# A change to a kernel

A Trainium2 kernel in Tile for eight cores. Each change is traced through the code before it is run; then its result is given, and at the end why.

## The inputs

From the reference program:

~~~python
kernel_name = 'mk_adaln_d1_jaxref_r8_cde214'
_drawn_inputs = setup_float32
def setup_float32(seed: int=0):
    np.random.seed(seed)
    _w = jnp.asarray
    def _L0_attn_setup():
        import math
        import jax, jax.numpy as jnp
        import numpy as np
        N_HEADS = 16
        D_EMBED = 128
        key = jax.random.key(0)
        ks = jax.random.split(key, 5)
        b, l, d = (2, 256, D_EMBED)
        return {'x': jax.random.normal(ks[0], (b, l, d), dtype=jnp.float32), 'w_in': jax.random.normal(ks[1], (3 * d, d), dtype=jnp.float32) * 0.02, 'b_in': jax.random.normal(ks[2], (3 * d,), dtype=jnp.float32) * 0.02, 'w_out': jax.random.normal(ks[3], (d, d), dtype=jnp.float32) * 0.02, 'b_out': jax.random.normal(ks[4], (d,), dtype=jnp.float32) * 0.02}
    _L0_attn_in = _L0_attn_setup()
    def _L0_ffn_setup():
        import jax, jax.numpy as jnp
        import numpy as np
        B, S, D, E, F = (2, 256, 128, 14, 256)
        key = jax.random.key(0)
        k = jax.random.split(key, 4)
        h = jax.random.normal(k[0], (B, S, D), dtype=jnp.float32)
        router_w = jax.random.normal(k[1], (D, E), dtype=jnp.float32) * 0.02
        w1 = jax.random.uniform(k[2], (E, D, F), dtype=jnp.float32, minval=-1.0, maxval=1.0) * float(np.sqrt(6.0 / D))
        w2 = jax.random.uniform(k[3], (E, F, D), dtype=jnp.float32, minval=-1.0, maxval=1.0) * float(np.sqrt(6.0 / F))
        b1 = jnp.zeros((E, F), dtype=jnp.float32)
        b2 = jnp.zeros((E, D), dtype=jnp.float32)
        return {'h': h, 'router_w': router_w, 'w1': w1, 'b1': b1, 'w2': w2, 'b2': b2}
    _L0_ffn_in = _L0_ffn_setup()
    _L0_c = _w((lambda *s: np.random.randn(*s).astype(np.float32) * 0.05)(32, 128))
    _L0_wmod = _w((lambda *s: np.random.randn(*s).astype(np.float32) * 0.05)(128, 6 * 128) * 128 ** (-0.5))
    _d = {'L0_attn_x': _L0_attn_in['x'], 'L0_attn_w_in': _L0_attn_in['w_in'], 'L0_attn_b_in': _L0_attn_in['b_in'], 'L0_attn_w_out': _L0_attn_in['w_out'], 'L0_attn_b_out': _L0_attn_in['b_out'], 'L0_ffn_router_w': _L0_ffn_in['router_w'], 'L0_ffn_w1': _L0_ffn_in['w1'], 'L0_ffn_b1': _L0_ffn_in['b1'], 'L0_ffn_w2': _L0_ffn_in['w2'], 'L0_ffn_b2': _L0_ffn_in['b2'], 'L0_c': _L0_c, 'L0_wmod': _L0_wmod}
    _x0 = _d['L0_attn_x']
    _d['L0_attn_x'] = jax.random.normal(jax.random.fold_in(jax.random.key(0), 1), (32, 256, 128), dtype=_x0.dtype)
    del _x0
    return _d
def setup_float32(seed=0):
    import zlib
    import numpy as np
    out = dict(_drawn_inputs(seed))
    spreads = {'L0_ffn_b1': (0.0, 2.0), 'L0_ffn_b2': (0.0, 2.0)}
    factors = {'L0_attn_w_in': 4.175, 'L0_attn_b_in': 8.0, 'L0_attn_w_out': 4.152, 'L0_attn_b_out': 8.0}
    for name, (base, spread) in spreads.items():
        noise = np.random.default_rng([zlib.crc32(name.encode()), seed]).standard_normal(out[name].shape)
        drawn = base * np.exp(spread * noise) if base else spread * noise
        out[name] = jnp.asarray(drawn.astype(out[name].dtype))
    for name, factor in factors.items():
        out[name] = (out[name] * factor).astype(out[name].dtype)
    return out
def setup_inputs():
    return {k: jnp.asarray(v).astype(jnp.bfloat16) for k, v in setup_float32(0).items()}
~~~

## The kernel

This version passes the check below. Lines that stand in the diff are not repeated here, as marked.

~~~python
# ... lines 1 to 4 stand in the diff
I32 = mybir.dt.int32
ALU = mybir.AluOpType
ACT = mybir.ActivationFunctionType
AX = mybir.AxisListType
ET = mybir.EngineType
NB = 4
E = 14
CAP = 48
S = E * CAP
KP = 112
KT = S // KP
W2 = 2 * CAP
CH = [(0, 5), (5, 10), (10, 14)]
# ... lines 18 to 40 stand in the diff
    return {"L0_attn_x": (cores, None, None), "L0_c": (cores, None)}
def kernel(tc, ins, outs):
    nc = tc.nc
    V, A, P, T = nc.vector, nc.scalar, nc.gpsimd, nc.tensor
    out = outs[0]
    x_d, c_d, wmod_d = ins["L0_attn_x"], ins["L0_c"], ins["L0_wmod"]
    w_in_d, b_in_d = ins["L0_attn_w_in"], ins["L0_attn_b_in"]
    w_out_d, b_out_d = ins["L0_attn_w_out"], ins["L0_attn_b_out"]
    rw_d, w1_d, b1_d = ins["L0_ffn_router_w"], ins["L0_ffn_w1"], ins["L0_ffn_b1"]
    w2_d, b2_d = ins["L0_ffn_w2"], ins["L0_ffn_b2"]
    with (
        tc.sbuf_pool(name="const", bufs=1) as cp,
        tc.psum_pool(name="banks", bufs=1) as pp,
    ):
        phys = [pp.tile([128, 512], F32, name=f"bank{i}") for i in range(8)]
        made = [0]
        def bank(dt=F32):
            p = phys[BANKS[made[0]] if made[0] < len(BANKS) else made[0] % 7]
            made[0] += 1
            return p[:] if dt == F32 else p[:].bitcast(dt)
        def sb(shape, dt, name):
            return cp.tile(shape, dt, name=name)
# ... lines 63 to 70 stand in the diff
        wout = sb([128, 128], BF16, "wout")
        win = sb([128, 3, 128], BF16, "win")
        binc = sb([128, 3], BF16, "binc")
        bout = sb([128, 1], BF16, "bout")
        rw = sb([128, E], BF16, "rw")
        w1 = sb([128, E, 128, 2], BF16, "w1")
        w2 = sb([128, E, 2, 128], BF16, "w2")
        b1 = sb([128, 256], BF16, "b1")
        b2 = sb([E, 128], BF16, "b2")
        def load_x(h):
            nc.sync.dma_start(
                out=x_sb[:, 2 * h : 2 * h + 2, :].rearrange("p b (j d) -> p b j d", j=2),
                in_=x_d[2 * h : 2 * h + 2].rearrange("b (p j) d -> p b j d", j=2),
            )
        nc.sync.dma_start(out=ct[:], in_=c_d[:, :].rearrange("b d -> d b"))
        load_x(0)
        nc.sync.dma_start(out=wmod[:], in_=wmod_d[:, :])
        nc.sync.dma_start(out=wout[:], in_=w_out_d[:, :])
        nc.sync.dma_start(out=win[:], in_=w_in_d[:, :].rearrange("(k p) d -> p k d", p=128))
        load_x(1)
        nc.sync.dma_start(out=binc[:], in_=b_in_d[:].rearrange("(k p) -> p k", p=128))
        nc.sync.dma_start(out=bout[:], in_=b_out_d[:].rearrange("(p o) -> p o", o=1))
        nc.sync.dma_start(out=rw[:], in_=rw_d[:, :])
        V.memset(b1[:], 0.0)
        nc.sync.dma_start(out=b1[0:E], in_=b1_d[:, :])
        nc.sync.dma_start(out=b2[:], in_=b2_d[:, :])
        for lo, hi in CH:
            nc.sync.dma_start(
                out=w1[:, lo:hi].rearrange("d e f i -> d e (f i)"), in_=w1_d[lo:hi].rearrange("e d f -> d e f"))
            nc.sync.dma_start(
                out=w2[:, lo:hi].rearrange("f e i d -> f e (i d)"),
                in_=w2_d[lo:hi].rearrange("e (f i) d -> f e (i d)", i=2))
# ... lines 103 to 109 stand in the diff
        cen = sb([128, 128], F32, "cen")
        pick = sb([128, 3, 16, 8], BF16, "pick")
        rwf = sb([128, E], F32, "rwf")
        desc = sb([128, E], F32, "desc")
        base = sb([1, E], BF16, "base")
        upper = sb([128, 128], BF16, "upper")
        iota_s = sb([128, S], FP16, "iota_s")
        iota_p = sb([128, KT], F32, "iota_p")
        op(V=lambda: V.memset(ones[:], 1.0))
        op(V=lambda: V.memset(onesf[:], 1.0))
        op(V=lambda: V.memset(eps[:], 1e-5))
        op(A=lambda: A.activation(warm[:, 0:1], onesf[:, 0:1], ACT.Tanh))
        def diagonal(t, src):
            return P.affine_select(t[:], src[:], [[1, 128]], ALU.is_equal, 0.0, base=0, channel_multiplier=-1)
        op(P=lambda: diagonal(ident, ones))
        for k in range(3):
            op(P=lambda k=k: P.affine_select(
                pick[:, k], ones[:].rearrange("p (h i) -> p h i", h=16),
                [[24, 16], [1, 8]], ALU.is_equal, 0.0, base=16 - 128 * k, channel_multiplier=-1))
        op(P=lambda: diagonal(identf, onesf))
        op(P=lambda: P.tensor_scalar(cen[:], identf[:], -1.0 / 128, None, ALU.add))
        op(P=lambda: P.tensor_copy(rwf[:], rw[:]))
        def iota(t, step, n, first, chan):
            return P.iota(t[:], [[step, n]], base=first, channel_multiplier=chan, allow_small_or_imprecise_dtypes=True)
        op(P=lambda: iota(desc, -1, E, E, 0))
        op(P=lambda: iota(base, CAP, E, 0, 0))
        op(P=lambda: P.affine_select(upper[:], ones[:], [[1, 128]], ALU.is_gt, 0.0, base=0, channel_multiplier=-1))
        op(P=lambda: iota(iota_s, 1, S, 0, 0))
        op(P=lambda: iota(iota_p, KP, KT, 0, 1))
        op(P=lambda: P.tensor_copy(identh[:], identf[:]))
        SA, CA1, SB, CB1 = range(4)
        th = sb([128, NB], F32, "th")
        hilo = sb([128, 2, NB], BF16, "hilo")
        sc = sb([128, NB], F32, "sc")
        op(A=lambda: A.activation(th[:], ct[:], ACT.Tanh, scale=0.5))
        op(A=lambda: A.activation(warm[:, 1:2], onesf[:, 0:1], ACT.Sqrt))
        op(V=lambda: V.scalar_tensor_tensor(hilo[:, 0, :], th[:], 1.0, ct[:], ALU.add, ALU.mult))
        op(V=lambda: V.scalar_tensor_tensor(sc[:], th[:], 1.0, ct[:], ALU.add, ALU.mult))
        op(V=lambda: V.tensor_tensor(hilo[:, 1, :], sc[:], hilo[:, 0, :], ALU.subtract))
        pm = [bank(), bank()]
        def mod_matmul(n, blk):
            o = pm[n > 1][:, n * NB : (n + 1) * NB]
            lhs = wmod[:, blk * 128 : (blk + 1) * 128]
            return [T.matmul(o, lhs, hilo[:, i, :], start=(i == 0), stop=(i == 1)) for i in range(2)]
        op(T=lambda: mod_matmul(0, 2) + mod_matmul(1, 5))
        op(T=lambda: mod_matmul(2, 0) + mod_matmul(3, 1) + mod_matmul(4, 3) + mod_matmul(5, 4))
        g2 = pm[0][:, 0 : 2 * NB]
        sgn = sb([128, 2 * NB], F32, "sgn")
        mag = sb([128, 2 * NB], F32, "mag")
        hg = sb([128, 2 * NB], F32, "hg")
        gb = sb([128, NB], F32, "gb")
        mod = sb([128, 4, NB], F32, "mod")
        op(V=lambda: V.tensor_scalar(sgn[:], g2, 0.0, 0.5, ALU.is_ge, ALU.subtract))
        op(V=lambda: V.tensor_tensor(mag[:], g2, sgn[:], ALU.mult))
        op(V=lambda: V.scalar_tensor_tensor(hg[:], mag[:], 0.25, sgn[:], ALU.max, ALU.mult))
        op(V=lambda: V.tensor_scalar(mod[:].rearrange("p k b -> p (k b)"), pm[1][:, 2 * NB : 6 * NB], 0.5, None,
                                     ALU.mult))
        op(V=lambda: V.tensor_scalar(mod[:, 1:4:2], mod[:, 1:4:2], 1.0, None, ALU.add))
        op(V=lambda: V.tensor_scalar(gb[:], hg[:, NB : 2 * NB], 2.0, None, ALU.mult))
        wot = sb([128, 128], BF16, "wot")
        wv = sb([128, 129], BF16, "wv")
# ... lines 171 to 185 stand in the diff
                               start=(k == 0), stop=False) for k in range(3)])
        op(T=lambda: [T.matmul(pv[:, 128:129], pick[:, k].rearrange("p h i -> p (h i)"), binc[:, k : k + 1],
                               start=False, stop=(k == 2)) for k in range(3)])
        copy(wv[:], pv[:, 0:129])
        op(T=lambda: [T.matmul(pgg[:, 0:129], wot[:], wv[:], start=True, stop=True)])
# ... lines 191 to 199 stand in the diff
                pe[:, 0:256], gmat[:], diag[:, 2 * h : 2 * h + 2].rearrange("p b d -> p (b d)"),
# ... lines 201 to 216 stand in the diff
        op(V=lambda: V.tensor_tensor(b2g[:], pb2[:, 0:E].unsqueeze(1).broadcast_to([128, NB, E]),
                                     gb[:].unsqueeze(2).broadcast_to([128, NB, E]), ALU.mult))
        x1 = sb([128, NB * 2, 128], F32, "x1")
        xn2b = sb([128, NB * 2, 128], BF16, "xn2b")
        slots = sb([128, NB * 2], F32, "slots")
# ... lines 222 to 228 stand in the diff
            for t in range(4):
                op(V=lambda t=t: V.bn_stats(st[:, t], src(t)))
            for t in range(4):
                op(V=lambda t=t: V.bn_aggr(mv[:, t], st[:, t]))
            op(A=lambda: A.activation(r[:], mv[:, :, 1], ACT.Sqrt, bias=eps[:]))
            op(V=lambda: V.reciprocal(r[:], r[:]))
            op(V=lambda: V.scalar_tensor_tensor(nm[:], mv[:, :, 0], -1.0, r[:], ALU.mult, ALU.mult))
            return r, nm
        def attention(h):
# ... lines 238 to 280 stand in the diff
            mask = sb([128, 4, E], BF16, f"mask{h}")
            mx, slh = sb([128, 4], F32, f"mx{h}"), sb([128, 4], FP16, f"slh{h}")
            cols = slice(4 * h, 4 * h + 4)
# ... lines 284 to 290 stand in the diff
            op(V=lambda: V.scalar_tensor_tensor(eq[:], d[:], 0.0, dsc, ALU.is_ge, ALU.mult))
            op(V=lambda: V.tensor_reduce(m2[:, cols], eq[:], AX.X, ALU.max))
            op(V=lambda: V.tensor_tensor(mask[:], dsc, m2[:, cols].unsqueeze(2).broadcast_to([128, 4, E]),
                                         ALU.is_equal))
            pr = bank()[:, 0 : 4 * E].rearrange("p (t e) -> p t e", e=E)
            op(T=lambda: [T.matmul(pr, ones[0:1, :], base[:].unsqueeze(1).broadcast_to([1, 4, E]),
                                   start=True, stop=False)])
            op(T=lambda: [T.matmul(pr, upper[:], mask[:], start=False, stop=False),
                          T.matmul(pr[:, 1:4:2], ones[:], mask[:, 0:4:2], start=False, stop=True)])
            op(T=lambda: [T.matmul(pcnt[:, (2 * h) * E : (2 * h + 2) * E].rearrange("p (g e) -> p g e", g=2),
# ... lines 301 to 414 stand in the diff
                    V.tensor_scalar(lowm[:], q[:], float(S), MISS, ALU.is_lt, ALU.mult)
# ... lines 416 to 428 stand in the diff
                for step in steps:
                    if step == "W":
                        T.matmul(phys[7][:, 0:256], ones[:], onesf[:].bitcast(BF16), start=True, stop=True)
                    else:
                        ops[int(step[:-1])][step[-1]]()
        plan = PLAN.split()
        cut = plan.index("X")
        issue(plan[:cut])
        overflow()
        issue(plan[cut + 1 :])
        with tc.collective(replica_groups=[list(range(8))], shared_outs=[t[:] for t in every], sems=NB) as cc:
            for b in range(NB):
                inc = cc.remote_dma_broadcast_einops(
                    every[b][:], x2[b][:], remote_sem=cc.sems[b], repeat="R p f -> S p R f")
                cc.wait_inc(cc.sems[b], inc, acquire=[every[b][:]])
        ov = out.rearrange("(r b) (p j) d -> b p r (j d)", b=NB, j=2)
        for b in range(NB):
            nc.sync.dma_start(out=ov[b], in_=every[b][:])
~~~

## The check

Each version is built for the chip and then run in the instruction-level simulator with its race detector on. The run must end, and the outputs must be finite and agree with the reference within bounds. A version can fail by a data race, a semaphore race, a deadlock, NaN or inf, wrong values, a read of memory that it has not written, or a refusal by the build. The simulator fills memory that was never written with NaN and refuses most reads of bytes that still belong to an earlier tile. Tile gives a tile its slot at its first write; tiles of one tag take their slots in the order in which the code first writes them, while other ready work may be reordered; a deadlock over slots is found when the kernel is built.

## Change 1, to the kernel above

~~~diff
--- before.py
+++ after.py
@@ -1,4 +1,4 @@
-from concourse import mybir
+from concourse import bass, mybir
 F32 = mybir.dt.float32
 BF16 = mybir.dt.bfloat16
 FP16 = mybir.dt.float16
@@ -18,23 +18,24 @@
 MISS = 8192.0
 ROUNDS = -(-256 // CAP)
 PLAN = """
-0V 2V 1V W W W 7P W 18A 5P W W 8P W 6P W W 4P 9P 59V 57T 3A 17A 60V 14P 20V 19V 56T 62V 21V 61V 22T 13P 66V 63V
-23T 65V 16P 64V 24V 32T 12P 67A 25V 11P 27V 15P 86V 80T 68V 28V 90V 69V 33T 84V 81T 10P 71A 70V 131T 30T W 88V
-83V W 72A W 26V W 48V W 40V 34A 42V 73A 74T 43V W 87V 31A 49V 41V 77T 75A 85V 35T W W 78V W 36A 89V 37V 44T 29V
-91A 38V 46T 39V 45A 58T 92V 47A 82T 93V 76T 96V 95A 94V 79T 104A 97V 50T 109V 106A 98T 110V 101T 113V 111V 51A
-52T 99A 108V 105T 115V 114V 112V 102A 107T 116A 53A 123A 117V 100T 118V 124V 103T 119A 125V 147V 54T 170T 143A W
-126V W 148V 145A 127V 144T 152V 150V 120A 128V 154V 151V 122A 146T 129V 55V 130V 121A 149V 132T 133T 162A W 153V
-134V W W 135V W 155A W 188V W 156V 190V 189T 194V 191T 163V 136V 196V 195T 137A 192A 164V 193V 197T 182T 165V
-198A 138V W 157V 166V W 159V 199A 206T 160V 158A 167V 139V 222T 207A 168V 213T 140V 176A 169V 141V 223A 177V
-171T 172T 142V 215T 214A 178V 173V 183A 220T 179V 174V 186V 208T 216A 243V 249V 221A 244T 245V 209A 250T 251V
-203V 246T 161A 187V 202V 217T 247A 248V 252T 219V 224T 254A 218V 210T 225V 253A 226V 277T 212V 261T 278A 200V
-270T 205V 262A 204V 263T 175V 211V 271A 180V 184T 201V 264A 227T 181V 235T 185A 275T 236A 265T 258V X 276A 267V
-228A 259V 237T 266V 229T 279T 256V 230A 260V 268T 238V 281V 231T 269A 280V 233T 255V 232V 272T 234V 257V 239T
-273V 241T 274V 282T 240V 284T 242V 290T 285A 283V 292T 291V 293A 286T 288T 287V 294T 289V 296T 295V 297V
+1V 0V 2V 198V W 199V W W 4P W 11P 18A 13P W 7P W W 6P W 5P W 8P 70V 64T 3A 17A 12P 71V 14P 74V 117T 20V 75V 65T
+68V 19V 9P 69V 30T 21V 72V 182T 73V 23T 66V 16P 76A 32T 15P 31V 27V 77V 129T 133V 78V 28V 33T 137V 10P 22T 82A
+81V 130T 80P 24V W 134V 34A 25V 79P 131A 48V 35T 26V 89T 136V W 41P 138V 36A 135V 85T 90A 140V 40P W 37V 139V
+86V 50T 49P 141A 44T 38V 43P 29V 61T 53A 142V 67T 55V 45A 42P 143V W 54V 144V 147A 87T 145P 56V 91T 39V 46T 62V
+132T 57V 105A 146P 94V 150T 47A 93V 148T 149T 98V 104A 151V 154T 95V 155A 83T 96V 152T 99V 84T 97V 100V 58T 169A
+158V 51T 159V 59A 101A 162V 60V 156T 52A 163V 102V 88T 160V 170A 153T 92T 161V 157T W 110V W 164V W 165V 111V W
+103V 166A W 112V W 106A 107P W 167V W 113V W 175V 109P W 114V W 176V W 115V 108P W 177V 116V 178V 168V 118T 119T
+179V W 173P 120V W 180V W 63A 172A 121V W 181V 200V 122P 174A 183T 184T 194T 202V 123A 201T 185V 188A 206V 195A
+203T 186V 171V 255P 207T 187V 253V 204A 196T 208V 254T 205A 259V 209T 261V 197A 212V 260T 211V 210A 262T 270P
+256T 267V 268V 227T 189V 257A 215V 217V 232T 228A 265V 269P 220T 124V 190V 258A 225T 125V 233A 264V 234T 221A
+218T 266P 226A 126V 191V 127V 192V 235A 285T 128V 193V 219A 229T 286A 236T 214P 231V 263A 222T 230V 237V 280T
+224V 271T 216P 223V 281A 273T 238V 272A 239T 274A 287T 241V 213P 275T 240V 288A 246T 277V 289T 276V 248A 278T
+247V 291V 242T 290V 279A 243T X 245V 244V 282T 249T 283V 250T 284V 292T 251V 299T 252V 294A 293V W 300V 301A
+295T 296T 302T 297V 303T 298V 304V 305V
 """
 BANKS = [
-    2, 3, 6, 4, 6, 4, 6, 6, 0, 0, 1, 0, 4, 2, 3, 4, 0, 5, 4, 6, 5, 4, 5, 1, 4, 3, 4, 6, 5, 1, 4, 6, 3, 3, 0, 0, 0,
-    5, 6, 5, 0, 4, 1, 4, 1, 1, 1, 0, 1, 6, 1, 6, 0, 0, 1, 1,
+    5, 5, 3, 6, 6, 5, 6, 6, 6, 0, 2, 0, 2, 2, 5, 2, 1, 3, 2, 2, 6, 5, 4, 1, 1, 5, 2, 4, 3, 3, 6, 5, 4, 4, 4, 3, 0,
+    0, 0, 0, 0, 2, 6, 0, 2, 5, 4, 3, 3, 2, 2, 0, 5, 4, 4, 4, 4, 0, 0,
 ]
 def input_shard_spec():
     cores = ("core_a", "core_b", "hbm")
@@ -63,8 +64,6 @@
         ops = []
         def op(**variants):
             ops.append(variants)
-        def now(**variants):
-            next(iter(variants.values()))()
         ct = sb([128, NB], BF16, "ct")
         x_sb = sb([128, NB, 256], BF16, "x_sb")
         wmod = sb([128, 768], BF16, "wmod")
@@ -103,7 +102,7 @@
         ones = sb([128, 128], BF16, "ones")
         onesf = sb([128, 128], F32, "onesf")
         eps = sb([128, 1], F32, "eps")
-        warm = sb([128, 2], F32, "warm")
+        warm = sb([128, 3], F32, "warm")
         ident = sb([128, 128], BF16, "ident")
         identf = sb([128, 128], F32, "identf")
         identh = sb([128, 128], FP16, "identh")
@@ -171,15 +170,21 @@
         gmat = sb([128, 128], BF16, "gmat")
         kcol = sb([128, 1], F32, "kcol")
         kcolb = sb([128, 1], BF16, "kcolb")
-        ccol = sb([128, NB], F32, "ccol")
+        kcoll = sb([128, 1], BF16, "kcoll")
         diag = sb([128, NB, 128], BF16, "diag")
         wb = sb([128, NB, 128], BF16, "wb")
         pwt, pv, pgg = bank(BF16), bank(), bank()
         def copy(dst, src):
             op(A=lambda: A.copy(dst, src), V=lambda: V.tensor_copy(dst, src))
+        def both(fn):
+            op(V=lambda: fn(V), P=lambda: fn(P))
         def affine(dst, src, scale, bias):
             op(A=lambda: A.activation(dst, src, ACT.Identity, bias=bias, scale=scale),
                V=lambda: V.tensor_scalar(dst, src, scale, bias, ALU.mult, ALU.add))
+        def affine3(dst, src, scale, bias):
+            op(A=lambda: A.activation(dst, src, ACT.Identity, bias=bias, scale=scale),
+               V=lambda: V.tensor_scalar(dst, src, scale, bias, ALU.mult, ALU.add),
+               P=lambda: P.tensor_scalar(dst, src, scale, bias, ALU.mult, ALU.add))
         op(T=lambda: [T.transpose(pwt[:, 0:128], wout[:], ident[:])])
         copy(wot[:], pwt[:, 0:128])
         op(T=lambda: [T.matmul(pv[:, 0:128], pick[:, k].rearrange("p h i -> p (h i)"), win[:, k, :],
@@ -191,9 +196,9 @@
         copy(gmat[:], pgg[:, 0:128])
         op(V=lambda: V.tensor_tensor(kcol[:], pgg[:, 128:129], bout[:], ALU.add))
         op(V=lambda: V.tensor_copy(kcolb[:], kcol[:]))
-        op(V=lambda: V.tensor_scalar(ccol[:], hg[:, 0:NB], kcol[:], 2.0, ALU.mult, ALU.mult))
+        op(V=lambda: V.tensor_tensor(kcoll[:], kcol[:], kcolb[:], ALU.subtract))
         for b in range(NB):
-            op(V=lambda b=b: V.tensor_scalar(diag[:, b], ident[:], hg[:, b : b + 1], 2.0, ALU.mult, ALU.mult))
+            both(lambda e, b=b: e.tensor_scalar(diag[:, b], ident[:], hg[:, b : b + 1], 2.0, ALU.mult, ALU.mult))
         for h in range(2):
             pe = bank()
             op(T=lambda h=h, pe=pe: [T.matmul(
@@ -201,16 +206,29 @@
                 start=True, stop=True)])
             copy(wb[:, 2 * h : 2 * h + 2].rearrange("p b d -> p (b d)"), pe[:, 0:256])
         rwb = sb([128, 2, NB, E], F32, "rwb")
-        rwc = sb([128, 2, NB, E], F32, "rwc")
+        rwt = sb([128, NB, E], F32, "rwt")
+        gr = sb([128, NB, E], F32, "gr")
+        rc2, gr2, wr2 = (sb([128, 2, NB, E], BF16, n) for n in ("rc2", "gr2", "wr2"))
         for k, row in enumerate((CB1, SB)):
-            op(V=lambda k=k, row=row: V.tensor_tensor(
+            both(lambda e, k=k, row=row: e.tensor_tensor(
                 rwb[:, k], rwf[:].unsqueeze(1).broadcast_to([128, NB, E]),
                 mod[:, row].unsqueeze(2).broadcast_to([128, NB, E]), ALU.mult))
-        prw = bank()
-        for k, m in enumerate((cen, onesf)):
-            op(T=lambda k=k, m=m: [T.matmul(prw[:, k * NB * E : (k + 1) * NB * E], m[:],
-                                            rwb[:, k].rearrange("p b e -> p (b e)"), start=True, stop=True)])
-            copy(rwc[:, k].rearrange("p b e -> p (b e)"), prw[:, k * NB * E : (k + 1) * NB * E])
+        prw, prt, pwr = bank()[:, 0 : NB * E], bank()[:, 0 : NB * E], bank()[:, 0 : NB * E]
+        def be(ap):
+            return ap.rearrange("p b e -> p (b e)")
+        op(T=lambda: [T.matmul(prw, cen[:], be(rwb[:, 0]), start=True, stop=True)])
+        op(T=lambda: [T.matmul(prt, onesf[:], be(rwb[:, 1]), start=True, stop=True)])
+        copy(be(rwt[:]), prt)
+        copy(be(rc2[:, 0]), prw)
+        op(V=lambda: V.tensor_tensor(be(rc2[:, 1]), prw, be(rc2[:, 0]), ALU.subtract))
+        ga2 = hg[:, 0:NB].unsqueeze(2).broadcast_to([128, NB, E])
+        prw3 = prw.rearrange("p (b e) -> p b e", e=E)
+        op(V=lambda: V.scalar_tensor_tensor(gr[:], prw3, 2.0, ga2, ALU.mult, ALU.mult))
+        copy(gr2[:, 0], gr[:])
+        op(V=lambda: V.tensor_tensor(gr2[:, 1], gr[:], gr2[:, 0], ALU.subtract))
+        op(T=lambda: [T.matmul(pwr, gmat[:], be(gr2[:, k]), start=(k == 0), stop=(k == 1)) for k in range(2)])
+        copy(be(wr2[:, 0]), pwr)
+        op(V=lambda: V.tensor_tensor(be(wr2[:, 1]), pwr, be(wr2[:, 0]), ALU.subtract))
         b2g = sb([128, NB, E], F32, "b2g")
         pb2 = bank(BF16)
         op(T=lambda: [T.transpose(pb2[:, 0:E], b2[:], ident[0:E, 0:E])])
@@ -222,7 +240,7 @@
         m2 = sb([128, NB * 2], F32, "m2")
         slotb = sb([128, NB, 256], FP16, "slotb")
         wgt = sb([128, NB * 2], F32, "wgt")
-        pcnt = bank()
+        pcnt = phys[7][:, 256:512]
         def norm_stats(tag, src):
             st, mv = sb([128, 4, 6], F32, tag + "s"), sb([128, 4, 2], F32, tag + "m")
             r, nm = sb([128, 4], F32, tag + "r"), sb([128, 4], F32, tag + "n")
@@ -238,43 +256,44 @@
             xs = x_sb[:, 2 * h : 2 * h + 2].rearrange("p b (j d) -> p (b j) d", j=2)
             xn = sb([128, 4, 128], BF16, f"xn{h}")
             ht = sb([128, 2, 256], BF16, f"ht{h}")
-            px, pxt, pt = bank(), bank(), bank(BF16)
+            px, pxt, pts = bank(), bank(BF16), [bank(BF16), bank(BF16)]
+            xt = sb([128, 4, 128], BF16, f"xt{h}")
+            pl = bank()[:, 0 : 4 * E].rearrange("p (t e) -> p t e", e=E)
             op(T=lambda: [T.matmul(px, ident[:], xs.rearrange("p t d -> p (t d)"), start=True, stop=False)])
-            op(T=lambda: [T.matmul(pxt[:, t * 128 : (t + 1) * 128], xs[:, t], ident[:], start=(t == 0), stop=False)
-                          for t in range(4)])
+            op(T=lambda: [T.transpose(pxt[:, t * 128 : (t + 1) * 128], xs[:, t], ident[:]) for t in range(4)])
+            copy(xt[:].rearrange("p t d -> p (t d)"), pxt[:, 0:512])
             op(T=lambda: [T.matmul(px.rearrange("p (g j d) -> p g j d", g=2, j=2), kcolb[:].broadcast_to([128, 128]),
                                    diag[:, 2 * h : 2 * h + 2].unsqueeze(2).broadcast_to([128, 2, 2, 128]),
                                    start=False, stop=False)])
             r, nm = norm_stats(f"l1{h}", lambda t: xs[:, t])
             for t in range(4):
-                affine(xn[:, t], xs[:, t], r[:, t : t + 1], nm[:, t : t + 1])
+                affine3(xn[:, t], xs[:, t], r[:, t : t + 1], nm[:, t : t + 1])
+            pair = slice(2 * h, 2 * h + 2)
+            op(T=lambda: [T.matmul(pl.rearrange("p (g j) e -> p g j e", g=2), kk[:].broadcast_to([128, 128]),
+                                   gr2[:, m, pair].unsqueeze(2).broadcast_to([128, 2, 2, E]),
+                                   start=(n == 0), stop=False)
+                          for n, (kk, m) in enumerate(((kcolb, 0), (kcoll, 0), (kcolb, 1)))])
+            op(T=lambda: [T.matmul(pl[:, t], xt[:, t], rc2[:, m, 2 * h + t // 2], start=False, stop=False)
+                          for t in range(4) for m in range(2)])
             for g in range(2):
                 b = 2 * h + g
-                op(T=lambda g=g: [T.transpose(pt[:, t * 128 : (t + 1) * 128], xn[:, t], ident[:])
-                                  for t in range(2 * g, 2 * g + 2)])
-                affine(ht[:, g], pt[:, g * 256 : (g + 1) * 256], mod[:, CA1, b : b + 1], mod[:, SA, b : b + 1])
-                def late(g=g, b=b):
-                    done = [T.matmul(px[:, t * 128 : (t + 1) * 128], ht[:, g, (t % 2) * 128 : (t % 2 + 1) * 128],
-                                     wb[:, b], start=False, stop=(t == 3)) for t in range(2 * g, 2 * g + 2)]
-                    return done + [T.matmul(pxt[:, g * 256 : (g + 1) * 256], wb[:, b], ht[:, g],
-                                            start=False, stop=(g == 1))]
-                op(T=late)
-            return px, pxt
-        def route(h, px, pxt):
-            x1t = sb([128, 4, 128], F32, f"x1t{h}")
-            pl = bank()[:, 0 : 4 * E].rearrange("p (t e) -> p t e", e=E)
+                op(T=lambda g=g: [T.transpose(pts[g][:, j * 128 : (j + 1) * 128], xn[:, 2 * g + j], ident[:])
+                                  for j in range(2)])
+                affine(ht[:, g], pts[g][:, 0:256], mod[:, CA1, b : b + 1], mod[:, SA, b : b + 1])
+                op(T=lambda g=g, b=b: [
+                    T.matmul(px[:, t * 128 : (t + 1) * 128], ht[:, g, (t % 2) * 128 : (t % 2 + 1) * 128],
+                             wb[:, b], start=False, stop=(t == 3)) for t in range(2 * g, 2 * g + 2)])
+                op(T=lambda g=g, b=b: [
+                    T.matmul(pl[:, t], ht[:, g, (t % 2) * 128 : (t % 2 + 1) * 128], wr2[:, m, b],
+                             start=False, stop=(t == 3 and m == 1)) for t in range(2 * g, 2 * g + 2) for m in range(2)])
+            return px, pl
+        def route(h, px, pl):
+            r, nm = norm_stats(f"l2{h}", lambda t: px[:, t * 128 : (t + 1) * 128])
             for g in range(2):
-                b = 2 * h + g
-                dst = x1t[:, 2 * g : 2 * g + 2].rearrange("p t d -> p (t d)")
-                src = pxt[:, g * 256 : (g + 1) * 256]
-                op(A=lambda dst=dst, src=src, b=b: A.activation(dst, src, ACT.Identity, bias=ccol[:, b : b + 1]),
-                   V=lambda dst=dst, src=src, b=b: V.tensor_scalar(dst, src, ccol[:, b : b + 1], None, ALU.add))
-                op(T=lambda g=g, b=b: [T.matmul(pl[:, t], x1t[:, t], rwc[:, 0, b], start=True, stop=True)
-                                       for t in range(2 * g, 2 * g + 2)])
-            r, nm = norm_stats(f"l2{h}", lambda t: px[:, t * 128 : (t + 1) * 128])
+                copy(x1[:, 4 * h + 2 * g : 4 * h + 2 * g + 2].rearrange("p t d -> p (t d)"),
+                     px[:, g * 256 : (g + 1) * 256])
             for t in range(4):
-                affine(xn2b[:, 4 * h + t], px[:, t * 128 : (t + 1) * 128], r[:, t : t + 1], nm[:, t : t + 1])
-            copy(x1[:, 4 * h : 4 * h + 4].rearrange("p t d -> p (t d)"), px)
+                affine3(xn2b[:, 4 * h + t], x1[:, 4 * h + t], r[:, t : t + 1], nm[:, t : t + 1])
             lg, d = sb([128, 4, E], F32, f"lg{h}"), sb([128, 4, E], F32, f"d{h}")
             lh = sb([128, 4, E], F32, f"lh{h}")
             eq, rm = sb([128, 4, E], F32, f"eq{h}"), sb([128, 4, E], F32, f"rm{h}")
@@ -284,7 +303,7 @@
             op(V=lambda: V.tensor_tensor(lg[:], pl, r[:].unsqueeze(2).broadcast_to([128, 4, E]), ALU.mult))
             op(V=lambda: V.tensor_tensor(
                 lh[:].rearrange("p (g j) e -> p g j e", g=2), lg[:].rearrange("p (g j) e -> p g j e", g=2),
-                rwc[:, 1, 2 * h : 2 * h + 2].unsqueeze(2).broadcast_to([128, 2, 2, E]), ALU.add))
+                rwt[:, 2 * h : 2 * h + 2].unsqueeze(2).broadcast_to([128, 2, 2, E]), ALU.add))
             op(V=lambda: V.tensor_reduce(mx[:], lh[:], AX.X, ALU.max))
             op(V=lambda: V.tensor_tensor(d[:], lh[:], mx[:].unsqueeze(2).broadcast_to([128, 4, E]), ALU.subtract))
             dsc = desc[:].unsqueeze(1).broadcast_to([128, 4, E])
@@ -301,114 +320,114 @@
                                    ones[:], mask[:, j:4:2], start=(j == 0), stop=(j == 1)) for j in range(2)])
             op(V=lambda: V.tensor_tensor(rm[:], pr, mask[:], ALU.mult))
             op(V=lambda: V.tensor_reduce(slots[:, cols], rm[:], AX.X, ALU.add))
-            op(V=lambda: V.tensor_copy(slh[:], slots[:, cols]))
+            both(lambda e: e.tensor_copy(slh[:], slots[:, cols]))
             td, den = sb([128, 4, E], F32, f"td{h}"), sb([128, 4, E], F32, f"den{h}")
             inv, ex = sb([128, 4, E], F32, f"inv{h}"), sb([128, 4, E], F32, f"ex{h}")
             wsum = sb([128, 4], F32, f"wsum{h}")
             op(A=lambda: A.activation(td[:], d[:], ACT.Tanh, scale=0.5))
-            op(V=lambda: V.tensor_scalar(den[:], td[:], -1.0, 1.0, ALU.mult, ALU.add))
+            both(lambda e: e.tensor_scalar(den[:], td[:], -1.0, 1.0, ALU.mult, ALU.add))
             op(V=lambda: V.reciprocal(inv[:], den[:]))
             op(V=lambda: V.scalar_tensor_tensor(ex[:], td[:], 1.0, inv[:], ALU.add, ALU.mult))
             op(V=lambda: V.tensor_reduce(wsum[:], ex[:], AX.X, ALU.add))
             op(V=lambda: V.reciprocal(wgt[:, cols], wsum[:]))
             return slh
-        def slot_rows(op, h, slh):
+        def slot_rows(slh, dst):
+            n = dst.shape[1] // 128
             pq = bank()
             op(T=lambda: [T.matmul(pq[:, t * 128 : (t + 1) * 128], slh[:, t : t + 1].broadcast_to([128, 128]),
-                                   identh[:], start=True, stop=True) for t in range(4)])
-            dst = slotb[:, 2 * h : 2 * h + 2].rearrange("p b t -> p (b t)")
-            op(A=lambda: A.copy(dst, pq), V=lambda: V.tensor_copy(dst, pq))
-        def experts(op, h, slot, tag, finish):
-            xg = sb([128, E, 2, CAP], BF16, f"xg{tag}")
-            yt = sb([128, 2, E, CAP], BF16, f"yt{tag}")
-            for g in range(2):
-                b = 2 * h + g
+                                   identh[:], start=True, stop=True) for t in range(n)])
+            copy(dst, pq[:, 0 : n * 128])
+        def experts(groups, rows, tag, finish):
+            ng = len(groups)
+            w = ng * CAP
+            xg = sb([128, E, ng, CAP], BF16, f"xg{tag}")
+            yt = sb([128, ng, E, CAP], BF16, f"yt{tag}")
+            for g, (xin, slot, cb1, sbias, gbc, b2c) in enumerate(groups):
                 pg = [bank(), bank()]
                 for j in range(2):
-                    t = 2 * b + j
                     oh = sb([128, S], BF16, f"oh{tag}{g}{j}")
-                    op(V=lambda oh=oh, t=t: V.tensor_scalar(oh[:], iota_s[:], slot[:, t : t + 1], None, ALU.is_equal))
-                    op(T=lambda oh=oh, t=t, j=j, pg=pg: [
-                        T.matmul(pg[i][:, 0 : S // 2], xn2b[:, t], oh[:, i * (S // 2) : (i + 1) * (S // 2)],
+                    both(lambda e, oh=oh, j=j, slot=slot: e.tensor_scalar(
+                        oh[:], iota_s[:], slot[:, j : j + 1], None, ALU.is_equal))
+                    op(T=lambda oh=oh, j=j, pg=pg, xin=xin: [
+                        T.matmul(pg[i][:, 0 : S // 2], xin[:, j], oh[:, i * (S // 2) : (i + 1) * (S // 2)],
                                  start=(j == 0), stop=(j == 1)) for i in range(2)])
                 for i in range(2):
-                    src = pg[i][:, 0 : S // 2].rearrange("p (e r) -> p e r", r=CAP)
-                    dst = xg[:, 7 * i : 7 * i + 7, g]
-                    op(A=lambda dst=dst, src=src, b=b: A.activation(
-                           dst, src, ACT.Identity, bias=mod[:, SB, b : b + 1], scale=mod[:, CB1, b : b + 1]),
-                       V=lambda dst=dst, src=src, b=b: V.tensor_scalar(
-                           dst, src, mod[:, CB1, b : b + 1], mod[:, SB, b : b + 1], ALU.mult, ALU.add))
+                    affine(xg[:, 7 * i : 7 * i + 7, g], pg[i][:, 0 : S // 2].rearrange("p (e r) -> p e r", r=CAP),
+                           cb1, sbias)
             ohts = []
             for k in range(KT):
-                oht = sb([128, 512], BF16, f"oht{tag}{k}")
-                op(V=lambda oht=oht, k=k: V.tensor_scalar(
-                    oht[0:KP], slotb[0:KP, 2 * h : 2 * h + 2].rearrange("p b t -> p (b t)"),
-                    iota_p[0:KP, k : k + 1], None, ALU.is_equal))
+                oht = sb([128, ng * 256], BF16, f"oht{tag}{k}")
+                both(lambda e, oht=oht, k=k: e.tensor_scalar(
+                    oht[0:KP], rows[0:KP], iota_p[0:KP, k : k + 1], None, ALU.is_equal))
                 ohts.append(oht)
             for c, (lo, hi) in enumerate(CH):
-                n = (hi - lo) * W2
-                gl = sb([128, 2, 5 * W2], BF16, f"gl{tag}{c}")
+                n = (hi - lo) * w
+                gl = sb([128, 2, 5 * w], BF16, f"gl{tag}{c}")
                 for i in range(2):
                     ph = bank()
                     def up(i=i, ph=ph, lo=lo, hi=hi, n=n):
                         done = [T.matmul(ph[:, 0:n], b1[:].rearrange("e (f i) -> e f i", i=2)[:, :, i],
-                                         ident[:, lo:hi].unsqueeze(2).broadcast_to([128, hi - lo, W2]),
+                                         ident[:, lo:hi].unsqueeze(2).broadcast_to([128, hi - lo, w]),
                                          start=True, stop=False)]
                         return done + [
-                            T.matmul(ph[:, (e - lo) * W2 : (e - lo + 1) * W2], w1[:, e, :, i],
+                            T.matmul(ph[:, (e - lo) * w : (e - lo + 1) * w], w1[:, e, :, i],
                                      xg[:, e].rearrange("p g r -> p (g r)"), start=False, stop=(e == hi - 1))
                             for e in range(lo, hi)]
                     op(T=up)
                     op(A=lambda i=i, ph=ph, gl=gl, n=n: A.activation(gl[:, i, 0:n], ph[:, 0:n], ACT.Gelu))
                 pyt = bank()
                 op(T=lambda pyt=pyt, gl=gl, lo=lo, hi=hi: [
-                    T.matmul(pyt[:, (e - lo) * W2 : (e - lo + 1) * W2], w2[:, e, i],
-                             gl[:, i, (e - lo) * W2 : (e - lo + 1) * W2], start=(i == 0), stop=(i == 1))
+                    T.matmul(pyt[:, (e - lo) * w : (e - lo + 1) * w], w2[:, e, i],
+                             gl[:, i, (e - lo) * w : (e - lo + 1) * w], start=(i == 0), stop=(i == 1))
                     for e in range(lo, hi) for i in range(2)])
-                pv4 = pyt[:, 0:n].rearrange("p (e g r) -> p e g r", g=2, r=CAP)
-                for g in range(2):
-                    b = 2 * h + g
-                    op(V=lambda g=g, b=b, pv4=pv4, lo=lo, hi=hi: V.scalar_tensor_tensor(
-                        yt[:, g, lo:hi], pv4[:, :, g], gb[:, b : b + 1],
-                        b2g[:, b, lo:hi].unsqueeze(2).broadcast_to([128, hi - lo, CAP]), ALU.mult, ALU.add))
-            for g in range(2):
+                pv4 = pyt[:, 0:n].rearrange("p (e g r) -> p e g r", g=ng, r=CAP)
+                for g, (xin, slot, cb1, sbias, gbc, b2c) in enumerate(groups):
+                    op(V=lambda g=g, pv4=pv4, lo=lo, hi=hi, gbc=gbc, b2c=b2c: V.scalar_tensor_tensor(
+                        yt[:, g, lo:hi], pv4[:, :, g], gbc,
+                        b2c[:, lo:hi].unsqueeze(2).broadcast_to([128, hi - lo, CAP]), ALU.mult, ALU.add))
+            for g in range(ng):
                 ptr = bank(BF16).rearrange("p (k d) -> p k d", d=128)
                 ys = sb([128, KT, 128], BF16, f"ys{tag}{g}")
                 yf = yt[:, g].rearrange("p e r -> p (e r)")
-                for ks in (range(0, KT // 2), range(KT // 2, KT)):
-                    k0, k1 = ks[0], ks[-1] + 1
-                    op(T=lambda ks=ks, ptr=ptr, yf=yf: [
-                        T.transpose(ptr[0:KP, k], yf[:, k * KP : (k + 1) * KP], ident[:]) for k in ks])
-                    dst, src = ys[0:KP, k0:k1], ptr[0:KP, k0:k1]
-                    op(A=lambda dst=dst, src=src: A.copy(dst, src), V=lambda dst=dst, src=src: V.tensor_copy(dst, src))
+                op(T=lambda ptr=ptr, yf=yf: [
+                    T.transpose(ptr[0:KP, k], yf[:, k * KP : (k + 1) * KP], ident[:]) for k in range(KT)])
+                for k0, k1 in ((0, KT // 2), (KT // 2, KT)):
+                    copy(ys[0:KP, k0:k1], ptr[0:KP, k0:k1])
                 pcm = bank()
                 for j in range(2):
                     op(T=lambda g=g, j=j, pcm=pcm, ys=ys: [
                         T.matmul(pcm[:, j * 128 : (j + 1) * 128],
                                  ohts[k][0:KP, g * 256 + j * 128 : g * 256 + (j + 1) * 128], ys[0:KP, k],
                                  start=(k == 0), stop=(k == KT - 1)) for k in range(KT)])
-                    finish(op, 2 * (2 * h + g) + j, pcm[:, j * 128 : (j + 1) * 128])
+                for j in range(2):
+                    finish(2 * g + j, pcm[:, j * 128 : (j + 1) * 128])
         every = [sb([128, 8, 256], BF16, f"every{b}") for b in range(NB)]
         x2 = [sb([128, 256], BF16, f"x2_{b}") for b in range(NB)]
-        def output(op, t, src):
+        def output(t, src):
             dst = x2[t // 2][:, (t % 2) * 128 : (t % 2 + 1) * 128]
             op(V=lambda: V.scalar_tensor_tensor(dst, src, wgt[:, t : t + 1], x1[:, t], ALU.mult, ALU.add))
-        att = [attention(h) for h in range(2)]
-        slhs = [route(h, *att[h]) for h in range(2)]
+        op(A=lambda: A.activation(warm[:, 2:3], onesf[:, 0:1], ACT.Gelu))
+        slhs = [route(h, *attention(h)) for h in range(2)]
+        rows = [slotb[:, 2 * h : 2 * h + 2].rearrange("p b t -> p (b t)") for h in range(2)]
         for h in range(2):
-            slot_rows(op, h, slhs[h])
+            slot_rows(slhs[h], rows[h])
         over = sb([128, 1], I32, "over")
         most = sb([128, 1], F32, "most")
         op(V=lambda: V.tensor_reduce(most[:], pcnt[:, 0 : NB * E], AX.X, ALU.max))
         op(V=lambda: V.tensor_scalar(over[:], most[:], float(CAP), None, ALU.is_gt))
         for h in range(2):
-            experts(op, h, slots, f"_{h}", output)
+            experts([(xn2b[:, 2 * b : 2 * b + 2], slots[:, 2 * b : 2 * b + 2], mod[:, CB1, b : b + 1], mod[:, SB, b : b + 1],
+                      gb[:, b : b + 1], b2g[:, b]) for b in (2 * h, 2 * h + 1)], rows[h], f"_{h}",
+                    lambda t, src, h=h: output(4 * h + t, src))
         def overflow():
             flag = nc.values_load(over[0:1, 0:1], min_val=0, max_val=1)
             with tc.If(flag > 0):
                 cur, q = sb([128, NB * 2], F32, "cur"), sb([128, NB * 2], F32, "q")
                 lowm, live = sb([128, NB * 2], F32, "lowm"), sb([128, NB * 2], F32, "live")
-                rows = [sb([128, 4], FP16, f"rows{h}") for h in range(2)]
+                xin, slot = sb([128, 2, 128], BF16, "xin"), sb([128, 2], F32, "slot")
+                slot16, row = sb([128, 2], FP16, "slot16"), sb([128, 256], FP16, "row")
+                cols, b2c = sb([128, 3], F32, "cols"), sb([128, E], F32, "b2c")
+                sums, wg = sb([128, 2, 128], F32, "sums"), sb([128, 2], F32, "wg")
                 V.tensor_copy(cur[:], slots[:])
                 with tc.For_i(0, ROUNDS):
                     V.scalar_tensor_tensor(q[:], m2[:], float(CAP), cur[:], ALU.mult, ALU.add)
@@ -416,13 +435,26 @@
                     V.tensor_scalar(live[:], q[:], float(S + CAP), MISS, ALU.is_ge, ALU.mult)
                     V.tensor_tensor(live[:], live[:], lowm[:], ALU.add)
                     V.tensor_tensor(live[:], live[:], cur[:], ALU.add)
-                    def add(op, t, src):
-                        V.scalar_tensor_tensor(x1[:, t], src, wgt[:, t : t + 1], x1[:, t], ALU.mult, ALU.add)
-                    for h in range(2):
-                        V.tensor_copy(rows[h][:], live[:, 4 * h : 4 * h + 4])
-                        slot_rows(now, h, rows[h])
-                        experts(now, h, live, f"r{h}", add)
                     V.tensor_scalar(cur[:], cur[:], -float(CAP), None, ALU.add)
+                    with tc.For_i(0, NB) as b:
+                        two = bass.ds(b * 2, 2)
+                        V.tensor_copy(xin[:], xn2b[:, two])
+                        V.tensor_copy(slot[:], live[:, two])
+                        V.tensor_copy(slot16[:], live[:, two])
+                        for n, src in enumerate((mod[:, CB1], mod[:, SB], gb[:])):
+                            V.tensor_copy(cols[:, n : n + 1], src[:, bass.ds(b, 1)])
+                        V.tensor_copy(b2c[:], b2g[:, bass.ds(b, 1)].rearrange("p o e -> p (o e)"))
+                        V.tensor_copy(wg[:], wgt[:, two])
+                        V.tensor_copy(sums[:], x1[:, two])
+                        def add(t, src):
+                            op(V=lambda: V.scalar_tensor_tensor(
+                                sums[:, t], src, wg[:, t : t + 1], sums[:, t], ALU.mult, ALU.add))
+                        start = len(ops)
+                        slot_rows(slot16, row[:])
+                        experts([(xin, slot, cols[:, 0:1], cols[:, 1:2], cols[:, 2:3], b2c)], row, "r", add)
+                        for step in ops[start:]:
+                            next(iter(step.values()))()
+                        V.tensor_copy(x1[:, two], sums[:])
                 V.memset(wgt[:], 0.0)
         def issue(steps):
             with tc.manual_schedule(engines={ET.PE, ET.Activation, ET.DVE, ET.Pool, ET.SP}):
~~~

### Trace

1. Hunks in order.
   - Import: `bass` is added.
   - `PLAN` and `BANKS`: new issue order, new bank numbers.
   - `now` is dropped. `warm` becomes [128, 3].
   - `ccol` gives way to `kcoll`. `both` and `affine3` add Pool variants, and `diag` uses `both`.
   - `rwc` is split into `rwt`, `gr`, `rc2`, `gr2`, `wr2`, with PSUM views `prw`, `prt`, `pwr`.
   - `pcnt = bank()` becomes `pcnt = phys[7][:, 256:512]`.
   - `attention` accumulates logits in `pl`; `route` copies `px` into `x1` and normalises from there.
   - `slot_rows` is generalised to a given `dst` and `experts` to a list of groups.
   - `overflow` loops over batches with dynamic slices and runs `ops[start:]` directly.

2. Plan entries are indices into `ops`, so the ops must be numbered. Constants: 0 `ones`, 1 `onesf`, 2 `eps`, 3 tanh warm-up, 4 `ident`, 5 to 7 `pick`, 8 `identf`, 9 `cen`, 10 `rwf`, 11 `desc`, 12 `base`, 13 `upper`, 14 `iota_s`, 15 `iota_p`, 16 `identh`. Modulation: 17 `th`, 18 sqrt warm-up, 19 to 21 `hilo`/`sc`, 22 and 23 matmuls, 24 to 29 vector ops. Weights: 30 to 36 up to `gmat`, 37 to 39 `kcol`, `kcolb`, `kcoll`, 40 to 43 `diag`, 44 to 47 `wb`, 48 and 49 `rwb`, 50 and 51 matmuls, 52 `rwt`, 53 and 54 `rc2`, 55 `gr`, 56 and 57 `gr2`, 58 `pwr`, 59 and 60 `wr2`, 61 `pb2`, 62 `b2g`, 63 gelu warm-up. The plan's `61T`, `62V` and `63A` agree with this.

3. `slhs = [route(h, *attention(h)) for h in range(2)]` records attention 0, then route 0.
   - Attention 0: 64 and 65 T, 66 `xt`, 67 T, 68 to 78 statistics (76 on ScalarE), 79 to 82 `xn`, 83 and 84 T, 85 to 88 for g=0, 89 to 92 for g=1. The plan's `76A`, `79P`, `80P`, `81V`, `82A` agree.
   - Route 0: 93 to 103 statistics, 104 and 105 `x1`, 106 to 109 `xn2b`, 110 `lg`, 111 `lh`, 112 `mx`, 113 `d`, 114 `eq`, 115 `m2`, 116 `mask`, 117 and 118 the two `pr` ops, 119 the `pcnt` matmuls, 120 `rm`, 121 `slots`, 122 `slh`, 123 `td`, 124 to 128 up to `wgt`. `117T 118T 119T` and `123A` agree.
   - The second half repeats 65 ops: 129 to 193, with `pcnt` at 184. `188A` (tanh) and `184T` agree.
   - `slot_rows`: 194 T, 195 copy, 196 T, 197 copy; the plan has `194T`, `195A`, `196T`, `197A`.

4. The next two ops follow in the source: 198 is `V.tensor_reduce(most[:], pcnt[:, 0 : NB * E], AX.X, ALU.max)` and 199 is `V.tensor_scalar(over[:], most[:], float(CAP), None, ALU.is_gt)`. Is the count off by one? `experts` begins at 200 with a one-hot (`200V`), then 201 T (`201T`), 202 V, 203 T, and 204 and 205 are affines (`204A`, `205A`). The anchors on both sides hold, so 198 and 199 are the overflow test.

5. Where does the plan issue them? Its first row is `1V 0V 2V 198V W 199V W W 4P ...`. `issue` walks this row in order, calling `ops[int(step[:-1])][step[-1]]()`. Thus the maximum over `pcnt` is the fourth instruction issued, before x has even been normalised.

6. Who writes `pcnt` before that? Its writers are 119 and 184, each a pair of `T.matmul(pcnt[:, (2 * h) * E : (2 * h + 2) * E]...)`. `119T` stands after `118T`, once the mask (116) exists; `184T` stands later still. `pcnt` is now columns 256 to 511 of `phys[7]`; the read covers columns 256 to 311.

7. Could the warm-up matmuls cover those columns? `T.matmul(phys[7][:, 0:256], ...)` covers columns 0 to 255 only, and the first `W` comes after `198V` in any case. No memset touches `phys[7]`. `BANKS` entries run from 0 to 6, so no `bank()` call recorded before the plan reaches bank 7. At `198V` the tile has had no write at all.

8. Can dependency tracking move the read behind the writers? Program order as traced puts the read first, so a later matmul into these bytes is a write after a read and must wait for the reader. Sync therefore keeps the read ahead. The read is certain on every schedule: 56 PSUM columns that nothing has written, NaN in the simulator. `most` would receive that, and `over` would be a comparison on it; the final counts never reach `over`.

9. Does the W traffic in bank 7 harm the counts otherwise? The Trainium skill's PSUM page says a `first_mm` matmul clears written-bits of the whole 2 KiB bank but leaves data. Each `pcnt` pair is issued in one op with no `W` between, so its accumulation is whole and later clears leave the sums. This suspicion closes; the fault is only the early reader.

10. `117T` is issued early and leaves its group open until `118T`. It needs `ones` (0) and `base` (12); `12P` stands before it. Its operands are written.

11. New Pool ops: `both` is used on `diag`, `rwb`, `slh`, `den`, one-hots and `oht`, all SBUF. `affine3` takes `xs` and `x1`, both SBUF, now that `x1` is copied out of `px` first. The Trainium skill states GpSimd cannot reach PSUM; no Pool operand here does.

12. The overflow body: `slot_rows(slot16, row[:])` has shape[1] = 256, so n = 2, and slot16 has two columns. `experts` with one group gives w = 48 and chunk widths 240, 240 and 192, within one bank. The tiles `xin`, `slot`, `cols`, `b2c`, `wg`, `sums` are each copied by VectorE before use. The first variant of each step is A, V or T; those with PSUM sources are A or V, each legal on them. Bank use falls to `made[0] % 7`, away from bank 7. It closes.

13. Weighing: the deciding fault is `198V` ahead of `119T` and `184T`, and ahead of the first `W`. The old private bank was replaced by a view of `phys[7]`, and the new order places its reader before every writer. The comparison could turn NaN into 0 and leave the outputs untouched, but the check also fails a read of unwritten memory, and that read happens first. Forecast: the version fails on a read of never-written PSUM by the overflow reduction, at the very start of the plan.

Verdict before the run: it reads memory that it has not written, or goes out of bounds (chance of passing: 5 in 100).

### Result

The version read memory that it had not written, or went out of bounds.

~~~text
concourse.bass_interp.WorkerFailure: Worker process crashed during simulation: 1 (exit code 1), 2 (exit code 1), 4 (exit code 1), 6 (exit code 1), 7 (exit code 1)
Worker 1 raised RuntimeError: Attempt to read data for psum tensor bank7_107 (id: 8) accessed memory that's uninitialized
(The other workers' errors are in this exception's `raised`, and on stderr.)
~~~

## Trying a fix

Steps 4 to 8 found this fault. The named tensor `bank7_107` is `phys[7]`, whose columns 256 to 311 `198V` reduces before `119T` or `184T` writes them. A repair must issue both `198V` and `199V` after `184T` and before `X`; moving the two plan entries keeps the new shared bank.

~~~diff
--- before.py
+++ after.py
@@ -19,5 +19,5 @@
 ROUNDS = -(-256 // CAP)
 PLAN = """
-1V 0V 2V 198V W 199V W W 4P W 11P 18A 13P W 7P W W 6P W 5P W 8P 70V 64T 3A 17A 12P 71V 14P 74V 117T 20V 75V 65T
+1V 0V 2V W W W W 4P W 11P 18A 13P W 7P W W 6P W 5P W 8P 70V 64T 3A 17A 12P 71V 14P 74V 117T 20V 75V 65T
 68V 19V 9P 69V 30T 21V 72V 182T 73V 23T 66V 16P 76A 32T 15P 31V 27V 77V 129T 133V 78V 28V 33T 137V 10P 22T 82A
 81V 130T 80P 24V W 134V 34A 25V 79P 131A 48V 35T 26V 89T 136V W 41P 138V 36A 135V 85T 90A 140V 40P W 37V 139V
@@ -26,5 +26,5 @@
 158V 51T 159V 59A 101A 162V 60V 156T 52A 163V 102V 88T 160V 170A 153T 92T 161V 157T W 110V W 164V W 165V 111V W
 103V 166A W 112V W 106A 107P W 167V W 113V W 175V 109P W 114V W 176V W 115V 108P W 177V 116V 178V 168V 118T 119T
-179V W 173P 120V W 180V W 63A 172A 121V W 181V 200V 122P 174A 183T 184T 194T 202V 123A 201T 185V 188A 206V 195A
+179V W 173P 120V W 180V W 63A 172A 121V W 181V 200V 122P 174A 183T 184T 198V 199V 194T 202V 123A 201T 185V 188A 206V 195A
 203T 186V 171V 255P 207T 187V 253V 204A 196T 208V 254T 205A 259V 209T 261V 197A 212V 260T 211V 210A 262T 270P
 256T 267V 268V 227T 189V 257A 215V 217V 232T 228A 265V 269P 220T 124V 190V 258A 225T 125V 233A 264V 234T 221A
~~~

Both halves of the counts now exist before the maximum, and `over` is ready before `X`. The earlier `W` matmuls touch only columns 0 to 255, so the sums from `119T` stay. The main risk is a second fault, hidden until now, in the new plan, in bank reuse or in the rewritten overflow loop. A recount of the 306 ops and of the early bank lifetimes shows none, so a pass is likely. Chance of passing: 85 in 100.

The patched version stopped with an error in the simulator.

~~~text
concourse.bass_interp.WorkerFailure: Worker process crashed during simulation: 1 (exit code 1), 2 (exit code 1), 3 (exit code 1), 4 (exit code 1), 5 (exit code 1), 6 (exit code 1), 7 (exit code 1), 8 (exit code 1)
Worker 1 raised RuntimeError: Attempt to read from psum tensor bank3_103 but that data is in the middle of an accumulation group.
(The other workers' errors are in this exception's `raised`, and on stderr.)
~~~

### A second try, on top of the first

The early read of bank 7 is gone, and a second fault that it hid now shows. The new message names bank 3 inside an open accumulation group. By `BANKS`, the second `px` is `phys[3]`. Its group opens at `129T`, runs through `132T` and `152T`, and closes only in `156T`, where `stop=(t == 3)` holds. The plan issues `169A`, `158V` and `159V`, which read that bank, between `152T` and `156T`. The new `BANKS` and `PLAN` set this off: the columns for t = 0 and 1 are finished, but the group is open. A repair can issue `156T` before these readers. Its inputs from `155A` and `47A` already stand earlier, so moving this one entry before `169A` suffices and leaves the group's flags alone.

~~~diff
--- before.py
+++ after.py
@@ -23,6 +23,6 @@
 81V 130T 80P 24V W 134V 34A 25V 79P 131A 48V 35T 26V 89T 136V W 41P 138V 36A 135V 85T 90A 140V 40P W 37V 139V
 86V 50T 49P 141A 44T 38V 43P 29V 61T 53A 142V 67T 55V 45A 42P 143V W 54V 144V 147A 87T 145P 56V 91T 39V 46T 62V
-132T 57V 105A 146P 94V 150T 47A 93V 148T 149T 98V 104A 151V 154T 95V 155A 83T 96V 152T 99V 84T 97V 100V 58T 169A
-158V 51T 159V 59A 101A 162V 60V 156T 52A 163V 102V 88T 160V 170A 153T 92T 161V 157T W 110V W 164V W 165V 111V W
+132T 57V 105A 146P 94V 150T 47A 93V 148T 149T 98V 104A 151V 154T 95V 155A 83T 96V 152T 99V 84T 97V 100V 58T 156T 169A
+158V 51T 159V 59A 101A 162V 60V 52A 163V 102V 88T 160V 170A 153T 92T 161V 157T W 110V W 164V W 165V 111V W
 103V 166A W 112V W 106A 107P W 167V W 113V W 175V 109P W 114V W 176V W 115V 108P W 177V 116V 178V 168V 118T 119T
 179V W 173P 120V W 180V W 63A 172A 121V W 181V 200V 122P 174A 183T 184T 198V 199V 194T 202V 123A 201T 185V 188A 206V 195A
~~~

With `156T` ahead of `169A` and `158V`, every read of the second `px` follows the group's stop. The first `px` is read only after `91T`, both `pl` groups close at `92T` and `157T` before `110V` and `175V`, and the gather pairs close before their copies, so no like slip is found. What remains is a numeric miss or a fault in the rewritten overflow loop, which neither run has been shown to reach. Chance of passing: 85 in 100.

The patched version passed the check.

The pass confirms that the counts precede `most`; that the `W` matmuls leave the counts follows from their columns, since a wrong count below `CAP` need not change an output. The patched version was not run on a chip. The late count test cures the unwritten read. The first try speaks of "moving the two plan entries", but its diff also adds a `W`: three stand between `2V` and `4P` before it and four after it. The extra one writes only columns 0 to 255 of `phys[7]` and has no part in the cure. That try's recount, which "shows none", missed the open group that the second run reported. Moving `156T` orders more than the finished columns 0 to 255 need: `169A`, `158V` and `159V` lose their lead over it. The move meets the simulator's rule; it does not change the values that these three read. Splitting `px` by g would keep that lead. "The new `BANKS` and `PLAN` set this off" is false: `BANKS` only picks the bank, and the `PLAN` order alone breaks the group.

## Why change 1 failed

Two rules decide. The first stands with the check: a version can fail by a read of memory that it has not written. Program order makes the later `pcnt` matmuls wait for the reader, not the reverse. Before the change the plan protected this: `186V`, the same reduction under its old index, stood after both writers, `133T` and `172T`.

The second rule comes from the second run's message: the simulator refuses a read of a PSUM group that is still open, even of columns whose sums are complete. The old plan protected the second `px` as well, with its closing `103T` before the first reader, `147V`.

A chip would be harmed by the early count test (not run), but the open group alone gives it no wrong value. The Trainium skill's PSUM page says that data persists between kernels, that a fresh process reads 0.0, and that a synchronised read in the middle of a group is allowed. So `over`, which guards `tc.If(flag > 0)`, would follow leftovers and a real overflow could be missed, while `169A`, `158V` and `159V` would read finished sums.

The trace in hindsight. The forecast was right, by the real cause of the first run: steps 5 to 8 place `198V` before `119T` and `184T`, and the recount of ops 0 to 205 holds.

Step 5, "the fourth instruction issued", is false: it is the fourth plan entry; the input `dma_start` calls and `V.memset(b1[:], 0.0)` come earlier.

Step 13, "The old private bank", is false: the old `pcnt` was the tenth `bank()` call, bank 0, and the call before it (`pb2`) and the second call after it (`pxt` of the first half) also map to bank 0.

The first run settles the doubt in step 13 whether an unwritten read stops the run. The trace never checked the second `px`, whose readers `169A`, `158V` and `159V` stood ahead of its closing `156T`; the second run showed that fault.

The pass of the patched version bears out steps 10 and 11 and agrees with step 9. For step 12 it shows that the overflow body builds; whether the inputs made any core enter it is not shown.

To carry over. When a rewritten issue plan refers to ops by index, number the ops and check that each reader stands after every writer whose values it needs, above all where a result buffer moves to a view that nothing else fills. In PSUM, check also that each reader stands after the matmul that closes the accumulation group: the simulator asks for this, though a chip allows a synchronised read before it.
